# A change to a kernel

A Trainium2 kernel in raw Bass for eight cores. Each change is traced through the code before it is run; then its result is given, and at the end why.

## The inputs

From the reference program:

~~~python
kernel_name = 'mk_audio_tower_d2_tok_audfeat512_r4_4fab04'
~~~

The reference program's inputs, by name, type and shape, before any split over the cores:

~~~text
x: float32 [4, 750, 128]
L0_tok_W_z: float32 [128, 128, 2]
L0_tok_b_z: float32 [128]
L0_tok_W_f: float32 [128, 128, 2]
L0_tok_b_f: float32 [128]
L0_tok_W_o: float32 [128, 128, 2]
L0_tok_b_o: float32 [128]
L0_attn_Wqk: float32 [128, 256]
L0_attn_bqk: float32 [256]
L0_attn_Wv: float32 [128, 128]
L0_attn_bv: float32 [128]
L0_attn_Wo: float32 [128, 128]
L0_attn_bo: float32 [128]
L0_attn_rotations: float32 [8, 4, 16]
L0_ffn_router_w: float32 [128, 4]
L0_ffn_router_b: float32 [4]
L0_ffn_enc_w1: float32 [4, 128, 256]
L0_ffn_enc_b1: float32 [4, 256]
L0_ffn_enc_w2: float32 [4, 256, 256]
L0_ffn_enc_b2: float32 [4, 256]
L0_ffn_enc_g: float32 [4, 256]
L0_ffn_enc_beta: float32 [4, 256]
L0_ffn_attn_in_w: float32 [4, 256, 768]
L0_ffn_attn_in_b: float32 [4, 768]
L0_ffn_attn_out_w: float32 [4, 256, 256]
L0_ffn_attn_out_b: float32 [4, 256]
L0_ffn_lstm_wi_f: float32 [4, 256, 1024]
L0_ffn_lstm_wh_f: float32 [4, 256, 1024]
L0_ffn_lstm_b_f: float32 [4, 1024]
L0_ffn_lstm_wi_b: float32 [4, 256, 1024]
L0_ffn_lstm_wh_b: float32 [4, 256, 1024]
L0_ffn_lstm_b_b: float32 [4, 1024]
L0_ffn_sig_w1: float32 [4, 512, 256]
L0_ffn_sig_b1: float32 [4, 256]
L0_ffn_sig_w2: float32 [4, 256, 256]
L0_ffn_sig_b2: float32 [4, 256]
L0_ffn_tan_w1: float32 [4, 512, 256]
L0_ffn_tan_b1: float32 [4, 256]
L0_ffn_tan_w2: float32 [4, 256, 256]
L0_ffn_tan_b2: float32 [4, 256]
L0_ffn_dec_w1: float32 [4, 256, 256]
L0_ffn_dec_b1: float32 [4, 256]
L0_ffn_dec_w2: float32 [4, 256, 128]
L0_ffn_dec_b2: float32 [4, 128]
L0_ffn_dec_g: float32 [4, 128]
L0_ffn_dec_beta: float32 [4, 128]
L1_attn_W_Q: float32 [128, 128]
L1_attn_W_K: float32 [128, 128]
L1_attn_W_V: float32 [128, 128]
L1_ffn_pos_w: float32 [128, 1, 3]
L1_ffn_pos_b: float32 [128]
L1_ffn_qkv_w: float32 [384, 128]
L1_ffn_qkv_b: float32 [384]
L1_ffn_wo_w: float32 [128, 128]
L1_ffn_wo_b: float32 [128]
~~~

## The kernel

This version passes the check below. Parts that the changes do not touch are left out, as marked.

~~~python
from contextlib import ExitStack
import concourse.bass as bass
from concourse import mybir
ALU = mybir.AluOpType
ACT = mybir.ActivationFunctionType
F32 = mybir.dt.float32
F16 = mybir.dt.float16
BF16 = mybir.dt.bfloat16
AX = mybir.AxisListType.X
P = 128
B, T, E = 1, 749, 4
D_EXPERT = 2 * P
BANK = 512
# ... lines 14 to 39 left out
GATE_COLS = 8
# ... lines 41 to 46 left out
def start_from_one(nc, sems):
    for s in sems:
        for each in s if isinstance(s, list) else (s,):
            for one in each if isinstance(each, list) else (each,):
                nc.gpsimd.sem_inc(one, 1)
# ... lines 52 to 621 left out
def stage_lstm_inputs(nc, o_in, sum_in, w_o, w_i, cols, xw, wh, w_mv, half_scale, w_inv):
# ... lines 623 to 625 left out
    with ExitStack() as ctx:
# ... lines 627 to 638 left out
        x_sb = sb("x", [P, 2, 2, XW, GATE_COLS])
# ... lines 640 to 654 left out
        peak_done, most_done, scale_step, scaled, hi_done, lo_done = (
            sem(n) for n in ("peak_done", "most_done", "scale_step", "scaled", "hi_done", "lo_done"))
# ... lines 657 to 662 left out
        def parts(n):
            d, e = divmod(n, E)
            pairs = w_mv[:, d, e].rearrange("p k j w x -> p (k j) w x")
            return raw[:, n % RAW].rearrange("p (y x) -> p y x", x=GATE_COLS * 32), pairs[:, :, 0], pairs[:, :, 1]
# ... lines 667 to 743 left out
        def _(pool):
            def load(n):
                if n >= RAW:
                    pool.wait_ge(lo_done, n - RAW + 1)
# ... lines 748 to 758 left out
        def _(act):
            act.wait_ge(twice_done, 1)
            for i in range(trips):
# ... lines 762 to 771 left out
                for e in range(E):
                    for n in range(16):
# ... lines 774 to 778 left out
                        if n == 12 and 2 <= job < N + 2:
                            act.wait_ge(scaled, 3 * (job - 1))
                            whole, high, _ = parts(job - 2)
                            nc.scalar.activation(high, whole, ACT.Copy).then_inc(hi_done, 1)
        @block.vector
        def _(dve):
# ... lines 785 to 790 left out
            def scales(n):
# ... lines 792 to 804 left out
                gates = raw[:, n % RAW].rearrange("p (x m c) -> p x m c", m=GATE_COLS, c=32)
                for (m0, m1), doubled in (((0, G_GATE), 1.0), ((G_GATE, O_GATE), 2.0), ((O_GATE, GATE_COLS), 1.0)):
                    nc.vector.tensor_scalar(gates[:, :, m0:m1], gates[:, :, m0:m1], inv, doubled, ALU.mult, ALU.mult).then_inc(scaled, 1)
            def low_parts(n):
                src, hi, lo = parts(n)
                dve.wait_ge(hi_done, n + 1)
                dve.wait_ge(scaled, 3 * n + 3)
                nc.vector.tensor_tensor(lo, src, hi, ALU.subtract).then_inc(lo_done, 1)
# ... lines 813 to 830 left out
            dve.wait_ge(lo_done, N)
# ... lines 832 to 1728 left out
                copy_sums(2 * Q_TILES - 1)
def stage_lstm(nc, w_mv, half_scale, xw, hist):
    SLOT = 16
    PARTS_IN = 2
    WIN = 3 * SLOT
    D = 2
    STARTS = [0] + list(range(8, T, LOAD))
    CHUNK_OF = [(lo, min(hi, T)) for lo, hi in zip(STARTS, STARTS[1:] + [T])]
    N_CHUNKS = len(CHUNK_OF)
    GROUPS = (tuple((0, e) for e in range(3)), tuple((1, e) for e in range(3)), ((0, 3), (1, 3)))
    A, B_, C = range(3)
    N = [len(chains) for chains in GROUPS]
    with ExitStack() as ctx:
        sems = []
        ctx.callback(end_stage, nc, sems)
        def sem(n):
            sems.append(nc.alloc_semaphore(f"lstm_{n}"))
            return sems[-1]
        def each_group(n, shape, dt=F32):
            return [ctx.enter_context(nc.sbuf_tensor(f"lstm_{n}{g}", shape(size), dt)) for g, size in enumerate(N)]
        xw_sb = ctx.enter_context(nc.sbuf_tensor("lstm_xw", [P, 2, D, E, LOAD, GATE_COLS], F32))
        h_st = each_group("h_st", lambda n: [P, n * (2 * WIN + 1) + SLOT], F16)
        zt = each_group("zt", lambda n: [P, 2, GATE_COLS, (PARTS_IN + 1) * SLOT])
        z_sb = each_group("z", lambda n: [P, GATE_COLS * n])
        gates = each_group("gates", lambda n: [P, GATE_COLS * n])
        o_sb = each_group("o", lambda n: [P, 2 * n])
        o_scale = each_group("o_scale", lambda n: [P, 2 * n])
        o_scaled = each_group("o_scaled", lambda n: [P, 2 * n])
        prod = each_group("prod", lambda n: [P, 4 * n])
        tc_sb = each_group("tc", lambda n: [P, 2 * n])
        z_ps = [ctx.enter_context(nc.psum_tensor(f"lstm_z_ps{g}", [P, BANK], F32)) for g in range(len(N))]
        zeroed, scale_kept = sem("zeroed"), sem("scale_kept")
        xw_loaded = [[sem(f"xw_loaded{d}_{k}") for k in range(2)] for d in range(D)]
        xw_put, z_ready, turned, z_done, o_turned, zo_done, tanh_done, o_done, prod_done, c_done, h_factors = (
            [sem(f"{n}{g}") for g in range(len(N))]
            for n in ("xw_put", "z_ready", "turned", "z_done", "o_turned", "zo_done", "tanh_done", "o_done", "prod_done",
                      "c_done", "h_factors"))
        hi_done, now_done, lo_done = ([sem(f"{n}{g}") for g in range(len(N))] for n in ("hi_done", "now_done", "lo_done"))
        block = ctx.enter_context(nc.Block())
        def window(c, k):
            return (2 * c + k) * WIN + c
        def lo_then_hi(g, c, k):
            at = window(c, k) - c
            return h_st[g][:, at:at + 2 * SLOT]
        def hi_alone(g, c, k):
            at = window(c, k) - c + SLOT
            return h_st[g][:, at:at + 2 * SLOT]
        def columns(g, part):
            shifted = h_st[g][:, 0:N[g] * (2 * WIN + 1)].rearrange("p (c x) -> p c x", c=N[g])
            return shifted[:, :, 0:2 * WIN].rearrange("p c (k y) -> p k c y", k=2)[:, :, :, part * SLOT]
        by_chain = lambda x, g: x.rearrange("p (k c) -> p k c", c=N[g])
        def time(d, j):
            return j if d == 0 else T - 1 - j
        def factors(g):
            return by_chain(o_scaled[g][:], g), by_chain(tc_sb[g][:], g)
        def chunk(j):
            return next(n for n, (_, b) in enumerate(CHUNK_OF) if j < b)
        def over_chains(g, one):
            first, second = one(*GROUPS[g][0]), one(*GROUPS[g][1])
            rows, inner = first.ap[0], [list(pair) for pair in first.ap[1:]]
            return bass.AP(first.tensor, first.offset, [list(rows)] + inner + [[second.offset - first.offset, N[g]]])
        def now(g, j):
            return over_chains(g, lambda d, e: hist[:, d, :, time(d, j)].rearrange("p (k e) -> p k e", e=E)[:, :, e])
        def term(g, j):
            i = chunk(j)
            a, b = CHUNK_OF[i]
            return over_chains(g, lambda d, e: xw_sb[:, i % 2, d, e, j - a if d == 0 else b - 1 - j])
        @block.sync
        def _(sp):
            for i, (a, b) in enumerate(CHUNK_OF):
                for d in range(D):
                    if i >= 2:
                        sp.wait_ge(xw_put[d], CHUNK_OF[i - 2][1])
                        sp.wait_ge(xw_put[C], CHUNK_OF[i - 2][1])
                    first = a if d == 0 else T - b
                    sp.dma_start(xw_sb[:, i % 2, d, :, 0:b - a], xw[d].rearrange("e p t g -> p e t g")[:, :, first:first + b - a]
                                 ).then_inc(xw_loaded[d][i % 2], 16)
        @block.tensor
        def _(pe):
            pe.wait_ge(zeroed, 2 * len(N))
# ... lines 1809 to 1827 stand in the diff
            def put(g, j):
                i = chunk(j)
                if j == CHUNK_OF[i][0]:
                    for d in sorted({d for d, _ in GROUPS[g]}):
                        pool.wait_ge(xw_loaded[d][i % 2], 16 * (i // 2 + 1))
                nc.gpsimd.tensor_copy(zt[g][:, j % 2, :, PARTS_IN * SLOT:PARTS_IN * SLOT + N[g]], term(g, j)).then_inc(xw_put[g], 1)
            def out_factor(g, j):
                pool.wait_ge(o_done[g], j + 1)
                nc.gpsimd.tensor_tensor(o_scaled[g][:], o_sb[g][:], o_scale[g][:], ALU.mult).then_inc(h_factors[g], 1)
            def keep(g, j):
                o, tc = factors(g)
                pool.wait_ge(h_factors[g], 2 * j + 2)
                nc.gpsimd.tensor_tensor(now(g, j), o, tc, ALU.mult).then_inc(now_done[g], 1)
            def low(g, j):
                pool.wait_ge(hi_done[g], 1)
                nc.gpsimd.sem_inc(hi_done[g], -1)
                pool.wait_ge(now_done[g], j + 1)
                nc.gpsimd.tensor_tensor(columns(g, 0), now(g, j), columns(g, 1), ALU.subtract).then_inc(lo_done[g], 1)
            for j in range(2):
                for g in range(len(N)):
                    put(g, j)
            for j in range(T):
                if j:
                    keep(C, j - 1)
                    low(C, j - 1)
                out_factor(A, j)
                if j and j + 1 < T:
                    put(C, j + 1)
                keep(A, j)
                low(A, j)
                if j + 2 < T:
                    put(A, j + 2)
                out_factor(B_, j)
                keep(B_, j)
                low(B_, j)
                if j + 2 < T:
                    put(B_, j + 2)
                out_factor(C, j)
            keep(C, T - 1)
            for g in range(len(N)):
                pool.wait_ge(now_done[g], T)
        @block.scalar
        def _(act):
            def gate_tanh(g, j):
                act.wait_ge(z_done[g], j + 1)
                nc.scalar.activation(gates[g][:, 0:O_GATE * N[g]], z_sb[g][:, 0:O_GATE * N[g]], ACT.Tanh, scale=0.5).then_inc(tanh_done[g], 1)
            def out_gate(g, j):
                act.wait_ge(zo_done[g], j + 1)
                nc.scalar.activation(o_sb[g][:], z_sb[g][:, O_GATE * N[g]:], ACT.Sigmoid).then_inc(o_done[g], 1)
            def cell_tanh(g, j):
                act.wait_ge(c_done[g], j + 1)
                nc.scalar.activation(tc_sb[g][:], gates[g][:, O_GATE * N[g]:], ACT.Tanh, scale=0.5).then_inc(h_factors[g], 1)
            for j in range(T):
                if j:
                    cell_tanh(C, j - 1)
                for g in (A, B_):
                    gate_tanh(g, j)
                    out_gate(g, j)
                    cell_tanh(g, j)
                gate_tanh(C, j)
                out_gate(C, j)
            cell_tanh(C, T - 1)
        @block.vector
        def _(dve):
            def turn(g, j, m0, m1):
                return nc.vector.transpose(zt[g][:, j % 2, m0:m1, 0:PARTS_IN * SLOT], z_ps[g][:, m0 * 32:m1 * 32])
            def total(g, j, m0, m1):
                terms = zt[g][:, j % 2, m0:m1].rearrange("p m (x n) -> p m n x", n=SLOT)[:, :, 0:N[g]]
                return nc.vector.tensor_reduce(z_sb[g][:, m0 * N[g]:m1 * N[g]].rearrange("p (m c) -> p m c", c=N[g]), terms, AX, ALU.add)
            def gate_turn(g, j):
                dve.wait_ge(z_ready[g], j + 1)
                turn(g, j, 0, O_GATE).then_inc(turned[g], 1)
            def gate_total(g, j):
                dve.wait_ge(turned[g], j + 1)
                total(g, j, 0, O_GATE).then_inc(z_done[g], 1)
            def out_turn(g, j):
                if j + 1 < T:
                    dve.wait_ge(xw_put[g], j + 2)
                turn(g, j, O_GATE, GATE_COLS).then_inc(o_turned[g], 1)
            def out_total(g, j):
                dve.wait_ge(o_turned[g], j + 1)
                total(g, j, O_GATE, GATE_COLS).then_inc(zo_done[g], 1)
            def products(g, j):
                dve.wait_ge(tanh_done[g], j + 1)
                nc.vector.scalar_tensor_tensor(prod[g][:], gates[g][:, 0:4 * N[g]], 1.0, gates[g][:, 4 * N[g]:8 * N[g]], ALU.add, ALU.mult
                                               ).then_inc(prod_done[g], 1)
            def cell(g, j):
                dve.wait_ge(prod_done[g], j + 1)
                nc.vector.scalar_tensor_tensor(gates[g][:, 6 * N[g]:8 * N[g]], prod[g][:, 2 * N[g]:4 * N[g]], 0.5, prod[g][:, 0:2 * N[g]],
                                               ALU.mult, ALU.add).then_inc(c_done[g], 1)
            def high(g, j):
                o, tc = factors(g)
                dve.wait_ge(h_factors[g], 2 * j + 2)
                nc.vector.tensor_tensor(columns(g, 1), o, tc, ALU.mult).then_inc(hi_done[g], 2 if j + 1 < T else 1)
            for g, chains in enumerate(GROUPS):
                nc.vector.memset(h_st[g][:], 0.0).then_inc(zeroed, 1)
                nc.vector.memset(gates[g][:], 0.0).then_inc(zeroed, 1)
                for c, (d, e) in enumerate(chains):
                    nc.vector.tensor_scalar(by_chain(o_scale[g][:], g)[:, :, c], half_scale[:, d].rearrange("p (k e) -> p k e", e=E)[:, :, e],
                                            2.0, None, ALU.mult).then_inc(scale_kept, 1)
            dve.wait_ge(scale_kept, 2 * E)
            dve.wait_ge(zeroed, 2 * len(N))
            for g in range(len(N)):
                nc.vector.sem_inc(hi_done[g], 1)
                nc.vector.sem_inc(lo_done[g], 1)
            for g in range(len(N)):
                dve.wait_ge(xw_put[g], 1)
            for j in range(T):
                gate_turn(A, j)
                gate_total(A, j)
                out_turn(A, j)
                if j:
                    high(C, j - 1)
                out_total(A, j)
                products(A, j)
                cell(A, j)
                gate_turn(B_, j)
                high(A, j)
                gate_total(B_, j)
                out_turn(B_, j)
                out_total(B_, j)
                products(B_, j)
                gate_turn(C, j)
                cell(B_, j)
                gate_total(C, j)
                out_turn(C, j)
                high(B_, j)
                products(C, j)
                out_total(C, j)
                cell(C, j)
            high(C, T - 1)
def audio_tower(nc, a, out):
    def scratch(name, shape, dt=F32):
        return nc.dram_tensor(f"scratch_{name}", list(shape), dt, kind="Internal").ap()
    def attention(name, src, w, cols, v_bias, experts, heads, scale, own=None):
        units = experts * B * heads // QUAD
        queries = T if own is None else TH
        q = scratch(f"{name}_q", (units, 3, QUAD * HD, queries), BF16)
        k = scratch(f"{name}_k", (units, 3, QUAD * HD, T), BF16)
        v = scratch(f"{name}_v", (units, T, P))
        o = scratch(f"{name}_o", (units, QUAD * HD, queries))
        sums = scratch(f"{name}_sums", (units, QUAD * HD, queries))
        with ExitStack() as kept:
            early = EarlyUnits(nc, kept, name, q, k, v, units) if own is None else None
            stage_qkv(nc, f"{name}p", src, w, cols, v_bias, q, k, v, experts, heads, scale, own, early)
            if own is not None:
                stage_topk_attention(nc, name, q, k, v, o, sums, a["ident"], units)
            else:
                stage_softmax_attention(nc, name, o, sums, units, early)
        return o, sums
    h0, h1, h2, h3 = (scratch(f"h{n}", (P, B, T)) for n in range(4))
    n0, n1, n2, n3 = (scratch(f"n{n}", (P, B, T)) for n in range(4))
    h_own, n_own = scratch("h_own", (P, TH)), scratch("n_own", (P, TH))
    as_source = lambda n: n.rearrange("(e k p) b t -> e k p b t", e=1, k=1)
    by_batch = lambda pair: [o.rearrange("(b g) r t -> b (g r) t", b=B) for o in pair]
    by_expert = lambda pair: [o.rearrange("(e b g) r t -> e b (g r) t", e=E, b=B) for o in pair]
    stage_tok(nc, a["x"], a["w_tok"], a["b_tok"], h0)
    stage_norm(nc, "norm0", h0, n0)
    o0 = attention("att0", as_source(n0), a["w_qkv0"], a["cols_qkv0"], a["bv0"], 1, 8, 1.0 / 4.0)
    stage_norm(nc, "norm1", h0, n1, *by_batch(o0), a["wo0"], a["cols_o0"], h1)
    enc = scratch("enc", (E, 2, P, B, T))
    stage_encode(nc, n1, a["enc_w1"], a["enc_w2"], a["cols_enc"], enc)
    oe = attention("atte", enc, a["attn_in_w"], a["cols_qkve"], a["bve"], E, 16, 1.0 / 4.0)
    xw = scratch("xw", (2, E, P, T, GATE_COLS))
    recurrent = ExitStack()
    with recurrent:
        keep = lambda name, shape, dt=F32: recurrent.enter_context(nc.sbuf_tensor(f"lstm_{name}", shape, dt))
        w_mv = keep("w_mv", [P, 2, E, 2, 4, 2, GATE_COLS * 32], F16)
        half_scale, w_inv = keep("half_scale", [P, 2, 2 * E]), keep("w_inv", [P, 2 * E])
        stage_lstm_inputs(nc, *by_expert(oe), a["attn_out_w"], (a["wi_f"], a["wi_b"]), a["cols_xw"], xw, a["wh"], w_mv, half_scale, w_inv)
        hist = keep("hist", [P, 2, 2 * E, T])
        stage_lstm(nc, w_mv, half_scale, xw, hist)
        spare = w_mv[:].rearrange("p d e k j w x -> p (d e k j w x)").bitcast(F32)
        stage_decode(nc, hist, spare, w_inv, n1, h1, a["sig_w1"], a["sig_w2"], a["tan_w1"], a["tan_w2"], a["dec_w1"], a["dec_w2"],
                     a["router_w"], a["cols_dec"], h2)
    stage_norm(nc, "norm2", h2, n2)
    stage_retention(nc, n2, h2, a["w_q1"], a["w_k1"], a["w_v1"], a["decay"], h3)
    stage_norm(nc, "norm3", h3, n3, cols=a["cols_o1"], conv=True, pick=a["pick"], n_half=n_own, h_half=h_own)
    o1 = attention("att1", as_source(n3), a["w_qkv1"], a["cols_qkv1"], a["bv1"], 1, 8, float(P) ** -0.5, own=n_own)
    stage_norm(nc, "norm4", h_own.rearrange("p (b t) -> p b t", b=B), None, *by_batch(o1), a["wo1"], a["cols_o1"], out)
def kernel(**inputs):
    import numpy as np
    import concourse.bacc as bacc
    from concourse.bass_utils import run_bass_kernel_spmd as run
    g = {k: np.asarray(v) for k, v in inputs.items()}
    ffn = lambda n: g["L0_ffn_" + n]
    columns = lambda v: v.reshape(-1, P).T
    ecolumns = lambda v: v.reshape(E, -1, P).transpose(0, 2, 1)
    zero = np.zeros((P, 1), np.float32)
    tiles = lambda w: w.reshape(E, 2, P, GATE_COLS, 4, 32).transpose(0, 2, 1, 4, 3, 5).reshape(E, P, -1)
    off = P * (TILES - 1)
    distance = np.abs(np.arange(P)[:, None] - np.arange(off + T)[None] + off)
    decay = (0.96875 ** distance).astype(np.float32)
    taps = ("L0_tok_W_z", "L0_tok_W_f", "L0_tok_W_o")
    arrays = {
        "w_tok": np.stack([g[n].transpose(1, 2, 0) for n in taps], axis=1),
# ... lines 2024 to 2067 left out
~~~

## The check

Each version is built for the chip and then run in the instruction-level simulator with its race detector on. The run must end, and the outputs must be finite and agree with the reference within bounds. A version can fail by a data race, a semaphore race, a deadlock, NaN or inf, wrong values, a read of memory that it has not written, or a refusal by the build. The simulator fills memory that was never written with NaN and refuses most reads of bytes that still belong to an earlier tile. The race detector takes semaphore waits and drains, with what follows from them, as order. Queue order serves between TensorE's matmuls and transposes, except in the row-tile case below; on another engine it does not order a compute instruction's write after an earlier compute instruction's read, whatever the distance. It also counts as data races, when nothing orders them, two engines on one PSUM bank and 32-partition quadrant, reads included; two matmuls from different row tiles of one tiling mode into one bank and quadrant; and two Pool instructions in which different Q7 cores both read or both write the same 16 partitions, the cores being counted from each operand's start partition. A wait on an engine's compute instruction covers its earlier compute instructions. Most reads of SBUF or PSUM bytes last written under another tensor's name are refused, padding included.

## Change 1, to the kernel above

~~~diff
--- before.py
+++ after.py
@@ -1809,19 +1809,21 @@
             with nc.tensor.Fori(0, T):
                 for g, chains in enumerate(GROUPS):
                     pe.wait_ge(hi_done[g], 1)
-                    nc.tensor.sem_inc(hi_done[g], -1)
                     for c, (d, e) in enumerate(chains):
                         for k in range(2):
                             for tile in range(4):
-                                nc.tensor.matmul(z_ps[g][32 * tile:32 * tile + 32, 0:GATE_COLS * 32], hi_alone(g, c, k),
-                                                 w_mv[:, d, e, k, tile, 1], start=(c == 0 and k == 0), stop=False)
+                                mm = nc.tensor.matmul(z_ps[g][32 * tile:32 * tile + 32, 0:GATE_COLS * 32], hi_alone(g, c, k),
+                                                      w_mv[:, d, e, k, tile, 1], start=(c == 0 and k == 0), stop=False)
+                                if (c, k, tile) == (0, 0, 0):
+                                    mm.then_inc(hi_done[g], -1)
                     pe.wait_ge(lo_done[g], 1)
-                    nc.tensor.sem_inc(lo_done[g], -1)
                     for c, (d, e) in enumerate(chains):
                         for k in range(2):
                             for tile in range(4):
                                 mm = nc.tensor.matmul(z_ps[g][32 * tile:32 * tile + 32, 0:GATE_COLS * 32], lo_then_hi(g, c, k),
                                                       w_mv[:, d, e, k, tile, 0], start=False, stop=(c == N[g] - 1 and k == 1))
+                                if (c, k, tile) == (0, 0, 0):
+                                    mm.then_inc(lo_done[g], -1)
                     mm.then_inc(z_ready[g], 1)
         @block.gpsimd
         def _(pool):
~~~

### Trace

1. The diff, hunk by hunk (PE block only).
   - High half: `nc.tensor.sem_inc(hi_done[g], -1)`, which followed the wait, is removed. The -1 now rides on the matmul with `(c, k, tile) == (0, 0, 0)`.
   - Low half: the same move for `lo_done[g]`, onto the first `lo_then_hi` matmul.
   - `z_ps`, `h_st`, `w_mv`, start/stop flags and `mm.then_inc(z_ready[g], 1)` are unaltered.

2. Is any matmul given two updates, or none? In the low loop the tag is on the first matmul. `z_ready` goes on the last, with (c,k,tile) = (2,1,3) for A and B and (1,1,3) for C. These differ, so each carries one update. A negative step was already used in `sem_inc`; whether an engine instruction may carry one is not stated by the Trainium skill. Nothing printed refuses it.

3. Do memory orders depend on the moved decrements? `high(g, j)` overwrites the high columns after `h_factors[g] >= 2j+2`, which comes through both gate paths from `z_ready[g]`. That is posted by the last matmul of trip j, and matmuls complete in program order. `low` has the same `h_factors` chain through `now_done`. The decrement orders no data, so this closes.

4. `lo_done[A]`, by hand. The initial +1 makes 1; the trip 0 wait passes, and the first low matmul makes 0. Pool's `low(A, 0)` adds 1 only after `z_ready[A] = 1`, hence after that matmul. In trip 1 the wait meets Pool's increment, provided the preceding `hi_done[A]` wait really saw `high(A, 0)`. At j = 400 the count is again 0, 1, 0, so the low semaphore rests on the high one.

5. `hi_done[g]`, Pool as second consumer. `high` adds 2, or 1 at j = 748. Can Pool's `wait_ge(hi_done[g], 1)` at step j be met by a token left by PE? `now_done` is waited on later, but `keep` just before waits for `h_factors[g] >= 2j+2`, which follows `z_ready[g] >= j+1`. So the decrement on trip j's matmul has landed before, and Pool's own step j-1 decrement precedes it. Value 0 until `high`; closed. At j = 748, `high` adds 1 for Pool on A and B; C has no final `low`, as in the earlier code.

6. PE against its own delayed decrement: can the wait of trip j+1 be met by the token whose -1 is still riding on an unfinished matmul of trip j? A middle trip, j = 400:
   - A: before the trip 401 wait, PE waits for `hi_done[C]` in trip 400. That needs `high(C, 399)`, issued by DVE after `gate_turn(A, 400)` has waited for `z_ready[A] >= 401`. Ordered.
   - B: PE first waits for `hi_done[A]` in trip 401, from `high(A, 400)`, which follows `gate_turn(B, 400)` and its wait on `z_ready[B]`. Ordered.
   - C: PE first waits for `hi_done[B]` in trip 401, from `high(B, 400)`, after `gate_turn(C, 400)`. Ordered.

7. The first trips. All of `hi_done` and `lo_done` start at 1 by `nc.vector.sem_inc(hi_done[g], 1)`, so every wait of trip 0 passes without any `z_ready`. PE then reaches `pe.wait_ge(hi_done[A], 1)` of trip 1. The A argument of step 6 needs `high(C, j - 1)`, guarded by `if j:`; at j = 0 there is none. No wait lies between the first matmul of trip 0 and this wait that follows its completion.

8. What else could order them? Formerly the -1 was a separate instruction after the wait. Now it fires at matmul completion, and the Trainium skill (PSUM page) says the sequencer waits only for dispatch of earlier engine instructions, not completion. There are 23 + 24 + 48 + 32 = 127 further matmuls before the trip 1 wait. The skill gives a queue of 64, so in practice the first has probably finished and the value is 0. That is a matter of depth, not a wait or drain. Whether `Fori` drains at its back edge is not printed.

9. The consequence if taken strictly: the initial +1 and the later +2 can both meet the trip 1 wait on `hi_done[A]`, with the -1 unordered against it. Passing early would let `hi_alone` reads meet the `columns(A, 1)` write. In the simulated timing values would likely stay right.

10. Weighing: no deadlock follows, since tokens balance, and values and memory hold in likely timing. The one hole is trip 0 to trip 1 of group A. A semaphore race is forecast there; the doubt is whether the detector counts PE's in-order completion or the loop's back edge as order.

Verdict before the run: it fails with a semaphore race (chance of passing: 42 in 100).

### Result

The version failed with a semaphore race.

~~~text
SemaphoreRace: PE (I-10833) waits for semaphore $139 lstm_hi_done0 >= 1 but is not ordered after PE (I-10834) (decremented it to 0), which can make it false again: on hardware the wait may pass before that, after it, or never.
~~~

## Trying a fix

Step 7 found this: the message's $139 is `hi_done[A]`, I-10833 its wait and I-10834 the first A matmul carrying -1. Nothing orders the trip 1 wait after trip 0's completion. One PE wait on `z_ready[A]` after the groups supplies that order, keeping both moved decrements.

~~~diff
--- before.py
+++ after.py
@@ -1826,4 +1826,5 @@
                                     mm.then_inc(lo_done[g], -1)
                     mm.then_inc(z_ready[g], 1)
+                pe.wait_ge(z_ready[A], 1)
         @block.gpsimd
         def _(pool):
~~~

In trip 0 the new wait follows A's last matmul, whose completion covers the first one's -1. Later trips pass it at once, since `z_ready[A]` only grows, and rest on the `hi_done[C]` chain of step 6. No deadlock arises: the matmuls counted stand before the wait. The remaining risk is Pool's decrement of `hi_done[g]` beside the matmul's later one; with two tokens neither takes the other's, so a pass is likely. Chance of passing: 85 in 100.

The patched version passed the check.

The run confirms that trip 0 of group A was the only gap the check found: from trip 1 on the new wait is already met and adds no order. The patch cures the fault. It keeps both moved decrements. In trip 0 it holds PE no longer than the data require, since PE's next reads, trip 1's `hi_alone` reads, need `high(A, 0)`, itself after `z_ready[A]`. It was not run on a chip.

## Why change 1 failed

The rule is the check's: a wait must be ordered after an earlier decrement that can make it false. The Trainium skill's PSUM page supplies the other half, that an update attached to an engine instruction fires at its completion. Before the change `nc.tensor.sem_inc(hi_done[g], -1)` stood as PE's own instruction directly after the wait, ahead of every matmul of the group. Harm on a chip is unclear: 127 matmuls follow the first one, against a queue of 64, and they complete in order.

The trace in hindsight. Step 7 decided it, with step 6 for the later trips; the patched version, whose new wait adds order only in trip 0, agrees with both and with the single hole of step 10.

Step 3 concludes too much in "The decrement orders no data". Its order for the overwrite of the high columns holds, but the decrement decides which token meets the next `pe.wait_ge(hi_done[g], 1)`, and so whether the `hi_alone` reads follow the write by `high`; step 9 says as much. The count in step 8 holds: 24 + 24 for A, 48 for B and 32 for C make 128, so 127 follow the first matmul.

Steps 8 and 10 left open whether the loop's back edge, or PE's in-order completion, would count as order; the result shows that neither was accepted here. Step 2's doubt about a negative step on a matmul is settled for the build and simulator, since the message reports the decrement to 0. Step 9's "values would likely stay right" is a guess that the failing run does not test.

To carry over. When a semaphore decrement moves from a separate instruction after the wait onto a matmul or another engine instruction, it lands only at that instruction's completion. Check for every trip, the seeded first one included, that waits or drains order each later wait that the decrement can make false after that completion.
